# A change to a kernel

A Trainium2 kernel in Tile for eight cores. Each change is traced through the code before it is run; then its result is given, and at the end why.

## The inputs

From the reference program:

~~~python
kernel_name = 'mk_seq_preln_d1_jaxref_r8_ee496f'
~~~

The reference program's inputs, by name, type and shape, before any split over the cores:

~~~text
L0_attn_x: bfloat16 [1, 2048, 256]
L0_attn_Wq: bfloat16 [256, 256]
L0_attn_bq: bfloat16 [256]
L0_attn_Wk: bfloat16 [256, 64]
L0_attn_bk: bfloat16 [64]
L0_attn_Wv: bfloat16 [256, 64]
L0_attn_bv: bfloat16 [64]
L0_attn_Wo: bfloat16 [256, 256]
L0_attn_bo: bfloat16 [256]
L0_ffn_gate_w: bfloat16 [64, 256]
L0_ffn_experts_w1: bfloat16 [64, 176, 256]
L0_ffn_experts_w2: bfloat16 [64, 256, 176]
L0_ffn_shared_gate_up: bfloat16 [704, 256]
L0_ffn_shared_down: bfloat16 [256, 352]
~~~

## The kernel

This version passes the check below.

~~~python
import numpy as np
import ml_dtypes
import concourse.bass as bass
import concourse.tile as tile
from concourse import mybir
F32 = mybir.dt.float32
BF = mybir.dt.bfloat16
I32 = mybir.dt.int32
ACT = mybir.ActivationFunctionType
ALU = mybir.AluOpType
AX = mybir.AxisListType
NEG = -1.0e30
EPS = 1e-5
SHIFT = 66.0
SH = ("core_a", "core_b", "hbm")
def input_shard_spec():
    return {
        "L0_ffn_experts_w1": (SH, None, None),
        "L0_ffn_experts_w2": (SH, None, None),
    }
def _tables():
    freqs = 10000.0 ** (-(np.arange(0, 256, 2, dtype=np.float32) / np.float32(256)))
    freqs = freqs[:8].astype(np.float32)
    tab = np.zeros((8, 128, 514), np.float32)
    msk = np.zeros((8, 128, 384), np.float32)
    p = np.arange(128)
    d = p % 32
    isk = d >= 16
    m = (d % 16) // 2
    r = p % 32
    sgn = np.where(d % 2 == 0, -1.0, 1.0)
    for c in range(8):
        t = (8 * np.arange(256) + c).astype(np.float32)
        ang = (t[None, :] * freqs[m][:, None]).astype(np.float32)
        tab[c, :, 0:256] = np.where(isk[:, None], np.cos(ang), 1.0)
        tab[c, :, 256:512] = np.where(isk[:, None], np.sin(ang) * sgn[:, None], 0.0)
        tab[c, :, 512] = isk
        tab[c, :, 513] = d == 0
        ck = np.repeat(np.arange(8), 32)
        ik = np.tile(np.arange(32), 8)
        msk[c, :, 0:256] = np.where(
            (8 * ik + ck)[None, :] > (8 * r + c)[:, None], NEG, 0.0)
        ck = np.repeat(np.arange(8), 16)
        ik = np.tile(np.arange(16), 8)
        msk[c, :, 256:384] = np.where(
            ((8 * ik + ck)[None, :] > (8 * r + c)[:, None]) & (r < 16)[:, None], NEG, 0.0)
    fix = np.zeros((128, 128 + 128 + 64), np.float32)
    fix[:, 0:128] = np.eye(128)
    fix[:, 128:256] = (r[:, None] == (np.arange(128) % 32)[None, :])
    fix[:, 256:320] = (r[:, None] == (np.arange(64) % 16)[None, :])
    return tab, msk.astype(ml_dtypes.bfloat16), fix.astype(ml_dtypes.bfloat16)
SWAP = [i ^ 1 for i in range(32)]
SUMS = [16 + (i % 16) for i in range(32)]
CH = [128, 128, 96]
PIECES = [(0, 2), (2, 4), (4, 8), (8, 11)]
def kernel(tc, ins, outs):
    nc = tc.nc
    V, S, G, T, Y = nc.vector, nc.scalar, nc.gpsimd, nc.tensor, nc.sync
    x_in = ins["L0_attn_x"]
    out = outs[0]
    tab_np, msk_np, fix_np = _tables()
    tab_d = nc.inline_tensor(tab_np.reshape(1024, 514), name="tabs")
    msk_d = nc.inline_tensor(msk_np.reshape(1024, 384), name="masks")
    fix_d = nc.inline_tensor(fix_np, name="fixed")
    with tc.sbuf_pool(name="const", bufs=1) as cp, \
            tc.sbuf_pool(name="work", bufs=2) as wp, \
            tc.psum_pool(name="psS", bufs=2) as psS, \
            tc.psum_pool(name="psP", bufs=2) as psP, \
            tc.psum_pool(name="psY", bufs=1) as psY, \
            tc.psum_pool(name="psV", bufs=1) as psV:
        def big(dtype=F32, shape=(128, 2, 512)):
            return psS.tile(list(shape), dtype, name="S", tag="S")
        def ph_(dtype=F32, shape=(128, 512)):
            return psP.tile(list(shape), dtype, name="P", tag="P")
        def one(dtype=F32, shape=(128, 512)):
            return psP.tile(list(shape), dtype, name="M", tag="P")
        pid = Y.partition_id()
        xt = cp.tile([128, 2, 256], BF, name="xt")
        xv = x_in[0].rearrange("(a p c) h -> p a c h", a=2, p=128, c=8)
        Y.dma_start(out=xt[:].unsqueeze(2), in_=xv[:, :, bass.ds(pid, 1), :])
        wk0 = cp.tile([128, 2, 64], BF, name="wk0")
        wv0 = cp.tile([128, 2, 64], BF, name="wv0")
        wq0 = cp.tile([128, 2, 256], BF, name="wq0")
        fix = cp.tile([128, 320], BF, name="fix")
        S.dma_start(out=fix[:], in_=fix_d[:, :])
        S.dma_start(out=wk0[:], in_=ins["L0_attn_Wk"].rearrange("(k p) n -> p k n", p=128))
        S.dma_start(out=wv0[:], in_=ins["L0_attn_Wv"].rearrange("(k p) n -> p k n", p=128))
        S.dma_start(out=wq0[:], in_=ins["L0_attn_Wq"].rearrange("(k p) n -> p k n", p=128))
        tab = cp.tile([128, 514], F32, name="tab")
        Y.dma_start(out=tab[:], in_=tab_d[bass.ds(pid * 128, 128), :])
        msk = cp.tile([128, 384], BF, name="msk")
        Y.dma_start(out=msk[:], in_=msk_d[bass.ds(pid * 128, 128), :])
        w1r = cp.tile([128, 11, 256], BF, name="w1r", tag="R1")
        w1v = ins["L0_ffn_experts_w1"].rearrange("e i h -> (e i) h").rearrange("(p u) h -> p u h", u=11)
        Y.dma_start(out=w1r[:], in_=w1v)
        w2r = cp.tile([128, 2, 8, 176], BF, name="w2r", tag="R2")
        w2v = ins["L0_ffn_experts_w2"].rearrange("e (k p) i -> p k e i", p=128)
        for k in range(2):
            Y.dma_start(out=w2r[:, k], in_=w2v[:, k])
        wo = cp.tile([128, 4, 256], BF, name="wo")
        gwr = cp.tile([64, 256], BF, name="gwr")
        sur = cp.tile([128, 6, 256], BF, name="sur")
        sdr = cp.tile([128, 2, 352], BF, name="sdr")
        gu = ins["L0_ffn_shared_gate_up"]
        ident = fix[:, 0:128]
        oh1 = fix[:, 128:256]
        oh2 = fix[:, 256:320]
        wrm = cp.tile([128, 512], BF, name="wrm")
        V.memset(wrm[:], 0.0)
        wkv = cp.tile([128, 2, 4, 32], BF, name="wkv")
        wq = cp.tile([128, 2, 4, 4, 32], BF, name="wq")
        V.memset(wq[:], 0.0)
        bkv = cp.tile([128, 4, 32], BF, name="bkv")
        V.memset(bkv[:], 0.0)
        bq = cp.tile([128, 4, 4, 32], BF, name="bq")
        V.memset(bq[:], 0.0)
        ones = cp.tile([128, 256], BF, name="ones")
        V.memset(ones[:], 1.0)
        cst = cp.tile([128, 4], F32, name="cst")
        V.memset(cst[:, 0:1], 0.0)
        V.memset(cst[:, 1:2], -SHIFT)
        V.memset(cst[:, 2:4], -0.5)
        S.dma_start(out=bkv[0:1, :, 16:32], in_=ins["L0_attn_bk"].rearrange("(g d) -> g d", g=4).unsqueeze(0))
        S.dma_start(out=bkv[0:1, :, 0:16], in_=ins["L0_attn_bv"].rearrange("(g d) -> g d", g=4).unsqueeze(0))
        bqs = cp.tile([1, 256], BF, name="bqs")
        S.dma_start(out=bqs[:], in_=ins["L0_attn_bq"][:].unsqueeze(0))
        G.tensor_copy(out=bq[0:1, :, :, 16:32], in_=bqs[:].rearrange("o (g h d) -> o h g d", g=4, h=4))
        S.preload_act_table_set("exp_and_others")
        G.memset(wo[:], 0.0)
        V.tensor_copy(out=wkv[:, :, :, 0:16], in_=wv0[:].rearrange("p k (g d) -> p k g d", g=4))
        V.tensor_copy(out=wkv[:, :, :, 16:32], in_=wk0[:].rearrange("p k (g d) -> p k g d", g=4))
        for k in range(2):
            V.tensor_copy(out=wq[:, k, :, :, 16:32], in_=wq0[:, k, :].rearrange("p (g h d) -> p h g d", g=4, h=4))
        def warm(n):
            mw = big()[:, 0]
            for i in range(n):
                T.matmul(mw, lhsT=wrm[:, 0:128], rhs=wrm[:], start=True, stop=True)
        for g in range(4):
            Y.dma_start(out=wo[32 * g:32 * g + 16, :, :],
                        in_=ins["L0_attn_Wo"][64 * g:64 * g + 64, :].rearrange("(h d) n -> d h n", d=16))
        Y.dma_start(out=wo[16:32, 0, :], in_=ins["L0_attn_bo"][:].unsqueeze(0).broadcast_to([16, 256]))
        Y.dma_start(out=gwr[:], in_=ins["L0_ffn_gate_w"][:, :])
        for half in range(2):
            base = 352 * half
            Y.dma_start(out=sur[:, 3 * half:3 * half + 2, :],
                        in_=gu[base:base + 256, :].rearrange("(k p) h -> p k h", p=128))
            Y.dma_start(out=sur[0:96, 3 * half + 2, :], in_=gu[base + 256:base + 352, :])
        Y.dma_start(out=sdr[:], in_=ins["L0_ffn_shared_down"].rearrange("(k p) i -> p k i", p=128))
        esel = cp.tile([64, 64, 16], BF, name="esel")
        G.tensor_copy(out=esel[:], in_=ident[0:64, 0:64].unsqueeze(2).broadcast_to([64, 64, 16]))
        def layernorm(srcs, dsts, tag):
            n = len(srcs)
            st = wp.tile([128, n, 6], F32, name="lnst", tag=f"lnst{tag}")
            mv = wp.tile([128, n, 2], F32, name="lnmv", tag=f"lnmv{tag}")
            rs = wp.tile([128, 2, n], F32, name="lnrs", tag=f"lnrs{tag}")
            for i in range(n):
                V.bn_stats(out=st[:, i], in_=srcs[i])
            for i in range(n):
                V.bn_aggr(out=mv[:, i], in_=st[:, i])
            V.tensor_scalar_add(out=rs[:, 0], in0=mv[:, :, 1], scalar1=EPS)
            G.tensor_tensor(out=rs[:, 1], in0=rs[:, 0], in1=cst[:, 2:2 + n], op=ALU.pow)
            for i in range(n):
                V.tensor_scalar(out=dsts[i], in0=srcs[i], scalar1=mv[:, i, 0:1], scalar2=rs[:, 1, i:i + 1],
                                op0=ALU.subtract, op1=ALU.mult)
        groups = [list(range(8))]
        kvm = cp.tile([128, 256], BF, name="kvm")
        kva = cp.tile([128, 8, 256], BF, name="kva")
        wpk = cp.tile([128, 11, 512], BF, name="wpk")
        wall = [cp.tile([128, 8, 512 * (e - s)], BF, name=f"wall{s}") for s, e in PIECES]
        ym = [cp.tile([128, 256], BF, name=f"ym{a}") for a in range(2)]
        ya = [cp.tile([128, 8, 256], BF, name=f"ya{a}") for a in range(2)]
        NP = len(PIECES)
        with tc.collective(replica_groups=groups,
                           shared_outs=[kva[:]] + [w[:] for w in wall] + [y[:] for y in ya],
                           sems=3 + NP) as cc, tc.manual_schedule(engines={mybir.EngineType.PE}):
            if True:
                warm(18)
                xn = cp.tile([128, 2, 256], BF, name="xn", tag="XN")
                xT = cp.tile([128, 2, 256], BF, name="xT")
                layernorm([xt[:, 0, :], xt[:, 1, :]], [xn[:, 0, :], xn[:, 1, :]], "0")
                pt = one(BF, (128, 2, 2, 128))
                for a in range(2):
                    for k in range(2):
                        T.transpose(pt[:, k, a, :], xn[:, a, 128 * k:128 * k + 128], ident)
                V.tensor_copy(out=xT[:], in_=pt[:].rearrange("p k a t -> p k (a t)"))
                cosT, sinT = tab[:, 0:256], tab[:, 256:512]
                pkv = one(F32, (128, 256))[:]
                for k in range(2):
                    T.matmul(pkv, lhsT=wkv[:, k].rearrange("p g d -> p (g d)"), rhs=xT[:, k, :],
                             start=(k == 0), stop=False)
                T.matmul(pkv, lhsT=bkv[:].rearrange("p g d -> p (g d)"), rhs=ones[:], start=False, stop=True)
                t0 = wp.tile([128, 256], F32, name="t0", bufs=1)
                t1 = wp.tile([128, 256], F32, name="t1", bufs=1)
                V.stream_shuffle(out=t1[:], in_=pkv, mask=SWAP)
                V.tensor_tensor(out=t0[:], in0=pkv, in1=cosT, op=ALU.mult)
                V.tensor_tensor(out=t1[:], in0=t1[:], in1=sinT, op=ALU.mult)
                V.tensor_tensor(out=kvm[:], in0=t0[:], in1=t1[:], op=ALU.add)
                cc.remote_dma_broadcast_einops(kva[:], kvm[:], remote_sem=cc.sems[0],
                                               repeat="R p f -> S p R f")
                cc.wait_inc(cc.sems[0], 16, acquire=[kva[:]])
                q1 = cp.tile([128, 8, 4, 32], BF, name="q1")
                q2 = cp.tile([128, 8, 4, 32], BF, name="q2")
                def qproj(a):
                    pq = ph_()[:] if a == 0 else psY.tile([128, 512], F32, name="pq1", tag="Y")[:]
                    q0a = wp.tile([128, 4, 128], F32, name="q0a", tag="hb", bufs=2)
                    q0b = wp.tile([128, 4, 128], F32, name="q0b", tag="hb", bufs=2)
                    sl = slice(128 * a, 128 * a + 128)
                    pq3 = pq.rearrange("p (h t) -> p h t", h=4)
                    for h in range(4):
                        for k in range(2):
                            T.matmul(pq3[:, h, :], lhsT=wq[:, k, h].rearrange("p g d -> p (g d)"),
                                     rhs=xT[:, k, sl], start=(k == 0), stop=False)
                        T.matmul(pq3[:, h, :], lhsT=bq[:, h].rearrange("p g d -> p (g d)"),
                                 rhs=ones[:, 0:128], start=False, stop=True)
                    cosb = cosT[:, sl].unsqueeze(1).broadcast_to([128, 4, 128])
                    sinb = sinT[:, sl].unsqueeze(1).broadcast_to([128, 4, 128])
                    V.stream_shuffle(out=q0b[:].rearrange("p h t -> p (h t)"), in_=pq, mask=SWAP)
                    V.tensor_tensor(out=q0a[:], in0=pq3, in1=cosb, op=ALU.mult)
                    V.tensor_tensor(out=q0b[:], in0=q0b[:], in1=sinb, op=ALU.mult)
                    V.tensor_tensor(out=q1[:, 4 * a:4 * a + 4].rearrange("p b h i -> p h b i"),
                                    in0=q0a[:].rearrange("p h (b i) -> p h b i", b=4),
                                    in1=q0b[:].rearrange("p h (b i) -> p h b i", b=4), op=ALU.add)
                qproj(0)
                def w1t(o, u0, n):
                    for i in range(n):
                        for k in range(2):
                            T.transpose(o[:, i, 128 * k:128 * k + 128], w1r[:, u0 + i, 128 * k:128 * k + 128], ident)
                def w2t(o, u0, n):
                    for i in range(n):
                        for k in range(2):
                            T.transpose(o[:, i, 256 + 128 * k:384 + 128 * k],
                                        w2r[:, k].rearrange("p e (r u) -> p (e r) u", u=11)[:, :, u0 + i], ident)
                wA = big(BF, (128, 4, 512))
                w1t(wA, 0, 4)
                w2t(wA, 0, 4)
                S.copy(wpk[:, 0:2, :], wA[:, 0:2, :])
                S.copy(wpk[:, 2:4, :], wA[:, 2:4, :])
            def wsend(i):
                us, ue = PIECES[i]
                cc.remote_dma_broadcast_einops(wall[i][:], wpk[:, us:ue, :].rearrange("p u f -> p (u f)"),
                                               remote_sem=cc.sems[1 + i], repeat="R p f -> S p R f")
                cc.wait_inc(cc.sems[1 + i], 16, acquire=[wall[i][:]])
            def wlate(u0):
                n = min(2, 11 - u0)
                o = (psY if u0 % 4 == 0 else psV).tile([128, 2, 512], BF, name="wl", tag="Y" if u0 % 4 == 0 else "pv")
                w1t(o, u0, n)
                w2t(o, u0, n)
                S.copy(wpk[:, u0:u0 + n, :], o[:, 0:n, :])
            wsend(0)
            wsend(1)
            kau = cp.tile([128, 16, 8, 16], BF, name="kau")
            vau = cp.tile([128, 16, 4, 32], BF, name="vau")
            vre = cp.tile([128, 16, 8, 16], BF, name="vre", tag="R3")
            mpad = cp.tile([128, 8, 4, 32], BF, name="mpad")
            G.memset(mpad[:], 0.0)
            G.memset(vau[:], 1.0)
            kv5 = kva[:].rearrange("p c (j i) -> p j c i", i=16)
            p1n = {"n": 0, "y": False}
            def p1_step(b, g):
                ck, ni = (8, 32) if b == 0 else (1, 32 * b + 32)
                p1n["n"] += 1
                if p1n["n"] % 3 == 0 and p1n["y"]:
                    mb = psY.tile([128, 512], F32, name="mY", tag="Y")
                else:
                    mb = one()
                r = slice(32 * g, 32 * g + 32)
                o = mb[:, 0:ck * ni].rearrange("p (c i) -> p c i", c=ck)
                T.matmul(o, lhsT=q1[r, b].rearrange("p h i -> p (h i)"), rhs=kva[r, 0:ck, 0:ni],
                         start=True, stop=False)
                T.matmul(o[:, :, ni - 32:ni], lhsT=oh1[r, :],
                         rhs=msk[r, 0:32 * ck].rearrange("p (c i) -> p c i", c=ck),
                         start=False, stop=True)
                V.tensor_reduce(out=mpad[:, b, g, 0:1], in_=mb[:, 0:ck * ni], axis=AX.X, op=ALU.max, negate=True)
            def p1_fin(b):
                mt = one(BF, (128, 128))
                T.transpose(mt[:], mpad[:, b].rearrange("p g d -> p (g d)"), ident)
                V.tensor_tensor(out=q2[:, b], in0=mt[:].rearrange("p (h i) -> p h i", h=4),
                                in1=q1[:, b], op=ALU.add)
            def p1_steps(b):
                return [lambda g=g: p1_step(b, g) for g in range(4)] + [lambda: p1_fin(b)]
            on = cp.tile([128, 4, 256], BF, name="on")
            sr = cp.tile([128, 2, 4, 128], F32, name="sr", tag="R3")
            pvs = {}
            def qk(b, js, gp, bias):
                nj = 2 * b + 2
                s2 = big()
                pb = wp.tile([128, 2, 512], BF, name="pb", tag="pb", bufs=6)
                n = 0
                for jj, j in enumerate(js):
                    lh = j == nj - 1
                    w = 64 if lh else 128
                    for gg in range(2):
                        r = slice(64 * gp + 32 * gg, 64 * gp + 32 * gg + 32)
                        qs = q2[r, b, :, 16:32] if lh else q2[r, b]
                        T.matmul(s2[:, gg, 128 * jj:128 * jj + w].rearrange("p (h i) -> p h i", h=4),
                                 lhsT=kau[r, j].rearrange("p c i -> p (c i)"), rhs=qs,
                                 start=True, stop=(j < nj - 2))
                    if j >= nj - 2:
                        for gg in range(2):
                            r = slice(64 * gp + 32 * gg, 64 * gp + 32 * gg + 32)
                            o = s2[:, gg, 128 * jj:128 * jj + w]
                            o = o if lh else o.rearrange("p (h i) -> p h i", h=4)[:, :, 0:16]
                            rh = oh2[r, :] if lh else oh2[r, :].rearrange("p (h i) -> p h i", h=4)
                            T.matmul(o, lhsT=msk[r, 256:384], rhs=rh, start=False, stop=True)
                    n += w
                S.activation(pb[:, :, 0:n], s2[:, :, 0:n], ACT.Exp, bias=bias)
                return pb
            def pvmm(b, js, pbs):
                nj = 2 * b + 2
                if js[0] == 0:
                    pvs[b] = psV.tile([128, 256], F32, name="pv", tag="pv")
                pv = pvs[b][:, 0:128]
                for jj, j in enumerate(js):
                    lh = j == nj - 1
                    w = 64 if lh else 128
                    for g in range(4):
                        o = pv[32 * g:32 * g + 32, :]
                        o = o.rearrange("p (h i) -> p h i", h=4)[:, :, 16:32] if lh else o
                        rh = pbs[g // 2][:, g % 2, 128 * jj:128 * jj + w]
                        rh = rh.rearrange("p (h i) -> p h i", h=4) if lh else rh
                        T.matmul(o, lhsT=vau[:, j, g, :], rhs=rh, start=(j == 0), stop=lh,
                                 skip_group_check=True)
                if js[-1] == nj - 1:
                    bb = b % 4
                    pc = wp.tile([128, 128], F32, name="pvc")
                    V.tensor_copy(out=pc[:], in_=pv)
                    V.stream_shuffle(out=sr[:, 0, bb], in_=pc[:], mask=SUMS)
                    V.reciprocal(out=sr[:, 1, bb], in_=sr[:, 0, bb])
                    G.tensor_tensor(out=on[:, :, 32 * b:32 * b + 32], in0=pc[:].rearrange("p (h i) -> p h i", h=4),
                                    in1=sr[:, 1, bb].rearrange("p (h i) -> p h i", h=4), op=ALU.mult)
            x2 = cp.tile([128, 2, 256], F32, name="x2")
            xn2 = cp.tile([128, 2, 256], BF, name="xn2", tag="XN")
            xT2 = cp.tile([128, 2, 256], BF, name="xT2")
            cbs = cp.tile([128, 8, 256], BF, name="cbs")
            suT = cp.tile([128, 2, 704], BF, name="suT")
            sdT = cp.tile([128, 3, 256], BF, name="sdT")
            gT = cp.tile([128, 2, 64], BF, name="gT")
            def post(a, scale):
                sl = slice(128 * a, 128 * a + 128)
                pa = one(F32, (128, 256))[:]
                for h in range(4):
                    T.matmul(pa, lhsT=on[:, h, sl], rhs=wo[:, h, :], start=(h == 0), stop=(h == 3))
                V.tensor_tensor(out=x2[:, a, :], in0=pa, in1=xt[:, a, :], op=ALU.add)
                layernorm([x2[:, a, :]], [xn2[:, a, :]], f"p{a}")
                yield 2
                p2 = one(BF, (128, 2, 128))[:]
                for k in range(2):
                    T.transpose(p2[:, k, :], xn2[:, a, 128 * k:128 * k + 128], ident)
                V.tensor_copy(out=xT2[:, :, sl], in_=p2)
                yield 0
                pl = one(F32, (128, 64))[:]
                for k in range(2):
                    T.matmul(pl, lhsT=xT2[:, k, sl], rhs=gT[:, k, :], start=(k == 0), stop=(k == 1))
                lg = wp.tile([128, 64], F32, name="lg")
                V.tensor_copy(out=lg[:], in_=pl)
                t8 = wp.tile([128, 8], F32, name="t8")
                V.max(out=t8[:], in_=lg[:])
                nm = wp.tile([128, 1], F32, name="nm")
                V.tensor_scalar_mul(out=nm[:], in0=t8[:, 0:1], scalar1=-1.0)
                ex = wp.tile([128, 64], F32, name="ex")
                S.activation(ex[:], lg[:], ACT.Exp, bias=nm[:])
                cu = wp.tile([128, 64], F32, name="cu")
                sm = wp.tile([128, 2], F32, name="sm")
                V.scalar_tensor_tensor(out=cu[:], in0=lg[:], scalar=t8[:, 5:6], in1=ex[:],
                                       op0=ALU.is_ge, op1=ALU.mult, accum_out=sm[:, 0:1])
                V.reciprocal(out=sm[:, 1:2], in_=sm[:, 0:1])
                cb = wp.tile([128, 64], BF, name="cb")
                V.tensor_scalar(out=cb[:], in0=cu[:], scalar1=sm[:, 1:2], scalar2=scale, op0=ALU.mult, op1=ALU.mult)
                yield 2
                pc_ = one(BF, (128, 128))
                T.transpose(pc_[0:64, :], cb[:], ident)
                cT = wp.tile([64, 128], BF, name="cT")
                V.tensor_copy(out=cT[:], in_=pc_[0:64, :])
                yield 1
                for hf in range(2):
                    pc = one(F32, (128, 4, 128))
                    for g in range(4):
                        e0 = 8 * (4 * hf + g)
                        T.matmul(pc[:, g, :], lhsT=esel[:, e0:e0 + 8, :].rearrange("p e r -> p (e r)"), rhs=cT[:],
                                 start=True, stop=True)
                    V.tensor_copy(out=cbs[:, 4 * hf:4 * hf + 4, sl], in_=pc[:])
            def wsl(g, u):
                i = [k for k, (s, e) in enumerate(PIECES) if s <= u < e][0]
                o = 512 * (u - PIECES[i][0])
                return wall[i][:, g, o:o + 512]
            yps = [None, None]
            started = [False, False]
            def down(a, lhs, rhs, last=False):
                T.matmul(yps[a], lhsT=lhs, rhs=rhs, start=not started[a], stop=last, skip_group_check=True)
                started[a] = True
            def shared_up(a):
                sl = slice(128 * a, 128 * a + 128)
                hs = wp.tile([128, 3, 128], BF, name="hss", bufs=1)
                pg = [ph_()[:], ph_()[:]]
                for half in range(2):
                    for q in range(3):
                        n = CH[q]
                        o = 352 * half + 128 * q
                        for k in range(2):
                            T.matmul(pg[half][0:n, 128 * q:128 * q + 128], lhsT=suT[:, k, o:o + n],
                                     rhs=xT2[:, k, sl], start=(k == 0), stop=(k == 1))
                for (p, c0, c1) in ((128, 0, 256), (96, 256, 384)):
                    sg = wp.tile([128, 384], F32, name="sg", bufs=1)
                    h3 = hs[:].rearrange("p q t -> p (q t)")
                    if a == 0:
                        S.activation(sg[0:p, c0:c1], pg[0][0:p, c0:c1], ACT.Tanh, scale=0.5)
                        V.scalar_tensor_tensor(out=sg[0:p, c0:c1], in0=sg[0:p, c0:c1], scalar=1.0,
                                               in1=pg[0][0:p, c0:c1], op0=ALU.add, op1=ALU.mult)
                        V.tensor_tensor(out=h3[0:p, c0:c1], in0=sg[0:p, c0:c1], in1=pg[1][0:p, c0:c1], op=ALU.mult)
                    else:
                        S.activation(sg[0:p, c0:c1], pg[0][0:p, c0:c1], ACT.Silu)
                        V.scalar_tensor_tensor(out=h3[0:p, c0:c1], in0=sg[0:p, c0:c1], scalar=2.0,
                                               in1=pg[1][0:p, c0:c1], op0=ALU.mult, op1=ALU.mult)
                def fin():
                    for q in range(3):
                        n = CH[q]
                        down(a, hs[0:n, q, :], sdT[0:n, q, :])
                return fin
            def ffn_up(a, u, g0, ng, ph):
                sl = slice(128 * a, 128 * a + 128)
                ph3 = ph.rearrange("p (g t) -> p g t", g=ng)
                for i in range(ng):
                    w = wsl(g0 + i, u)
                    for k in range(2):
                        T.matmul(ph3[:, i, :], lhsT=w[:, 128 * k:128 * k + 128], rhs=xT2[:, k, sl],
                                 start=(k == 0), stop=(k == 1))
                if ng == 8:
                    hc = wp.tile([128, ng, 128], BF, name="hc8", tag="pb", bufs=6)
                    hd = wp.tile([128, ng, 128], BF, name="hd8", tag="pb", bufs=6)
                else:
                    hc = wp.tile([128, ng, 128], BF, name="hc", bufs=3)
                    hd = wp.tile([128, ng, 128], BF, name="hd", bufs=2)
                if a == 0:
                    hb = wp.tile([128, ng, 128], F32, name="hb", tag="hb", bufs=2)
                    S.activation(hb[:, 0:ng], ph3, ACT.Tanh, scale=0.5)
                    V.scalar_tensor_tensor(out=hd[:, 0:ng], in0=hb[:, 0:ng], scalar=1.0, in1=ph3,
                                           op0=ALU.add, op1=ALU.mult)
                else:
                    S.activation(hd[:, 0:ng], ph3, ACT.Silu)
                V.tensor_tensor(out=hc[:, 0:ng], in0=hd[:, 0:ng], in1=cbs[:, g0:g0 + ng, sl], op=ALU.mult)
                def fin(last=False):
                    for i in range(ng):
                        down(a, hc[:, i, :], wsl(g0 + i, u)[:, 256:512], last and i == ng - 1)
                return fin
            def keys(h, E):
                E.tensor_scalar(out=kau[:, 8 * h:8 * h + 8], in0=kv5[:, 8 * h:8 * h + 8], scalar1=tab[:, 512:513],
                                scalar2=tab[:, 513:514], op0=ALU.mult, op1=ALU.add)
            def vtrans(h):
                pv_ = ph_(BF, (128, 8, 128))[:]
                for j in range(8):
                    T.transpose(pv_[:, j, :], vre[:, 8 * h + j].rearrange("p c i -> p (c i)"), ident)
                V.tensor_copy(out=vau[:, 8 * h:8 * h + 8, :, 0:16],
                              in_=pv_.rearrange("p j (g d) -> p j g d", g=4)[:, :, :, 0:16])
            def shared_prep1():
                for k in range(2):
                    o_ = ph_(BF, (128, 1024))
                    for q in range(6):
                        n = CH[q % 3]
                        o = 352 * (q // 3) + 128 * (q % 3)
                        T.transpose(o_[:, o:o + n], sur[0:n, q, 128 * k:128 * k + 128], ident[0:n, 0:n])
                    S.copy(suT[:, k, :], o_[:, 0:704])
            def shared_prep2():
                o_ = ph_(BF, (128, 1024))
                for q in range(3):
                    n = CH[q]
                    for k in range(2):
                        T.transpose(o_[0:n, 256 * q + 128 * k:256 * q + 128 * k + 128],
                                    sdr[:, k, 128 * q:128 * q + n], ident)
                for k in range(2):
                    T.transpose(o_[:, 768 + 64 * k:832 + 64 * k], gwr[:, 128 * k:128 * k + 128], ident[0:64, 0:64])
                V.tensor_scalar_mul(out=sdT[:, 0:2, :], in0=o_[:, 0:512].rearrange("p (q n) -> p q n", q=2),
                                    scalar1=0.5)
                V.tensor_scalar_mul(out=sdT[0:96, 2, :], in0=o_[0:96, 512:768], scalar1=0.5)
                V.tensor_copy(out=gT[:], in_=o_[:, 768:896].rearrange("p (k n) -> p k n", k=2))
                G.tensor_scalar_mul(out=wo[:], in0=wo[:], scalar1=1.0 / 16.0)
            def wl(u0, send=None):
                wlate(u0)
                if send is not None:
                    wsend(send)
            wlate(4)
            wlate(6)
            wsend(2)
            f3 = p1_steps(3)
            f3[0]()
            f3[1]()
            keys(0, V)
            G.tensor_copy(out=vre[:, 0:8], in_=kv5[:, 0:8])
            keys(1, G)
            G.tensor_copy(out=vre[:, 8:16], in_=kv5[:, 8:16])
            wlate(8)
            f3[2]()
            f3[3]()
            wlate(10)
            wsend(3)
            f3[4]()
            qproj(1)
            p1n["y"] = True
            def pairs(bs):
                return [(b, list(range(j0, min(j0 + 4, 2 * b + 2)))) for b in bs for j0 in range(0, 2 * b + 2, 4)]
            work0, work1 = pairs((3, 2, 1, 0)), pairs((7, 6, 5, 4))
            work = work0 + work1
            ffn0 = [(u, 4 * h) for u in range(11) for h in range(2)]
            pend = []
            def ffn0_step():
                if ffn0:
                    u, g0 = ffn0.pop(0)
                    pend.append(ffn_up(0, u, g0, 4, ph_()[:]))
                if len(pend) > 2 or (pend and not ffn0):
                    pend.pop(0)()
            side, order = [], (2, 1, 0, 7, 6, 5, 4)
            fin = None
            need = {}
            for bb in order:
                st_ = p1_steps(bb)
                side.append(st_[0])
                if fin is not None:
                    side.append(fin[1])
                    need[fin[0]] = len(side)
                side += st_[1:4]
                fin = (bb, st_[4])
            side.append(fin[1])
            need[fin[0]] = len(side)
            sd = {"n": 0}
            def advance(upto):
                while sd["n"] < min(upto, len(side)):
                    side[sd["n"]]()
                    sd["n"] += 1
            gens = {}
            def start_post():
                p1n["y"] = False
                yps[0] = psY.tile([128, 256], F32, name="y0", tag="Y")[:]
                gens[0] = post(0, 0.5)
                next(gens[0])
            def step_post():
                next(gens[0], None)
            tasks = {0: [lambda: vtrans(0)], 9: [lambda: vtrans(1)], 10: [shared_prep1],
                     11: [shared_prep2], 15: [start_post], 18: [step_post], 19: [step_post], 22: [step_post],
                     23: [step_post], 24: [lambda: pend.append(shared_up(0))]}
            hist = []
            hold = 6
            hp = 0
            for i, (b, js) in enumerate(work):
                if js[0] == 0 and b in need:
                    advance(need[b])
                pbs = []
                for gp in range(2):
                    pbs.append(qk(b, js, gp, cst[:, 1:2]))
                    for f in tasks.get(hp, []):
                        f()
                    advance(sd["n"] + (2 if hp < 12 else 1))
                    if hp > 24 and len(ffn0) > hold:
                        ffn0_step()
                    hp += 1
                hist.append((b, js, pbs))
                if len(hist) > 1:
                    pvmm(*hist.pop(0))
            ffn0_step()
            while hist:
                pvmm(*hist.pop(0))
            ffn0_step()
            for n in post(1, 1.0):
                for _ in range(n):
                    ffn0_step()
            while ffn0 or pend:
                ffn0_step()
            yps[1] = psV.tile([128, 256], F32, name="y1", tag="pv")[:]
            ov = out[0].rearrange("(a p c) h -> p a c h", a=2, p=128, c=8)
            def send(a):
                V.tensor_tensor(out=ym[a][:], in0=yps[a], in1=x2[:, a, :], op=ALU.add)
                cc.remote_dma_broadcast_einops(ya[a][:], ym[a][:], remote_sem=cc.sems[1 + NP + a],
                                               repeat="R p f -> S p R f")
                cc.wait_inc(cc.sems[1 + NP + a], 16, acquire=[ya[a][:]])
                Y.dma_start(out=ov[:, a], in_=ya[a][:])
            send(0)
            pend.append(shared_up(1))
            for u in range(11):
                if u % 3 == 2:
                    for g0 in (0, 4):
                        pend.append(ffn_up(1, u, g0, 4, ph_()[:]))
                else:
                    pend.append(ffn_up(1, u, 0, 8, big()[:].rearrange("p a b -> p (a b)")))
                while len(pend) > 2:
                    pend.pop(0)()
            while pend:
                f = pend.pop(0)
                f(True) if not pend else f()
            send(1)
~~~

## The check

Each version is built for the chip and then run in the instruction-level simulator with its race detector on. The run must end, and the outputs must be finite and agree with the reference within bounds. A version can fail by a data race, a semaphore race, a deadlock, NaN or inf, wrong values, a read of memory that it has not written, or a refusal by the build. The simulator fills memory that was never written with NaN and refuses most reads of bytes that still belong to an earlier tile. Tile gives a tile its slot at its first write; tiles of one tag take their slots in the order in which the code first writes them, while other ready work may be reordered; a deadlock over slots is found when the kernel is built.

## Change 1, to the kernel above

~~~diff
--- before.py
+++ after.py
@@ -52,6 +52,8 @@
 SWAP = [i ^ 1 for i in range(32)]
 SUMS = [16 + (i % 16) for i in range(32)]
 CH = [128, 128, 96]
+BIG = 1.0e30
+ENGS = [mybir.EngineType.PE, mybir.EngineType.Activation, mybir.EngineType.DVE, mybir.EngineType.Pool]
 PIECES = [(0, 2), (2, 4), (4, 8), (8, 11)]
 def kernel(tc, ins, outs):
     nc = tc.nc
@@ -281,6 +283,8 @@
             on = cp.tile([128, 4, 256], BF, name="on")
             sr = cp.tile([128, 2, 4, 128], F32, name="sr", tag="R3")
             pvs = {}
+            ext = cp.tile([128, 2, 128], F32, name="ext")
+            G.memset(ext[:], 0.0)
             def qk(b, js, gp, bias):
                 nj = 2 * b + 2
                 s2 = big()
@@ -328,6 +332,82 @@
                     V.reciprocal(out=sr[:, 1, bb], in_=sr[:, 0, bb])
                     G.tensor_tensor(out=on[:, :, 32 * b:32 * b + 32], in0=pc[:].rearrange("p (h i) -> p h i", h=4),
                                     in1=sr[:, 1, bb].rearrange("p (h i) -> p h i", h=4), op=ALU.mult)
+                    G.tensor_tensor(out=ext[:], in0=ext[:], in1=sr[:, :, bb], op=ALU.add)
+            def flag():
+                em = wp.tile([128, 1], F32, name="em", bufs=1)
+                V.tensor_reduce(out=em[:], in_=ext[:].rearrange("p a f -> p (a f)"), axis=AX.X, op=ALU.max)
+                ok = wp.tile([128, 1], BF, name="ok", bufs=1)
+                V.tensor_scalar(out=ok[:], in0=em[:], scalar1=BIG, scalar2=None, op0=ALU.is_lt)
+                pf = one(F32, (128, 1))
+                T.matmul(pf[0:1, :], lhsT=ok[:], rhs=ones[:, 0:1], start=True, stop=True)
+                fi = wp.tile([1, 1], I32, name="fi", bufs=2)
+                V.tensor_scalar(out=fi[:], in0=pf[0:1, :], scalar1=127.5, scalar2=None, op0=ALU.is_lt)
+                return nc.values_load(
+                    fi[0:1, 0:1],
+                    skip_runtime_bounds_check_because="is_lt writes 0 or 1, and the value is only compared with 0")
+            def exact(b0, b1):
+                with tc.For_i(b0, b1, 1) as b:
+                    stg = wp.tile([128, 1024], BF, name="stg", tag="hb", bufs=2)
+                    qs, ks, kj, vj, qm = stg[:, 0:128], stg[:, 128:384], stg[:, 384:512], stg[:, 512:640], stg[:, 640:768]
+                    V.tensor_copy(out=qs, in_=q1[:, bass.ds(b, 1)].rearrange("p o h i -> p (o h i)"))
+                    mx = wp.tile([128, 2, 4], F32, name="mx", bufs=1)
+                    def rowmax(kb, slot, diag):
+                        V.tensor_copy(out=ks.rearrange("p (c i) -> p c i", c=8), in_=kva[:, :, bass.ds(kb * 32, 32)])
+                        for g in range(4):
+                            r = slice(32 * g, 32 * g + 32)
+                            mb = one()
+                            T.matmul(mb[:, 0:256], lhsT=qs[r], rhs=ks[r], start=True, stop=not diag)
+                            if diag:
+                                T.matmul(mb[:, 0:256], lhsT=oh1[r, :], rhs=msk[r, 0:256], start=False, stop=True)
+                            V.tensor_reduce(out=mx[:, slot, g:g + 1], in_=mb[:, 0:256], axis=AX.X, op=ALU.max)
+                    rowmax(b, 0, True)
+                    with tc.For_i(0, b, 1) as kb:
+                        rowmax(kb, 1, False)
+                        V.tensor_tensor(out=mx[:, 0], in0=mx[:, 0], in1=mx[:, 1], op=ALU.max)
+                    V.tensor_scalar_mul(out=mpad[:, 0, :, 0], in0=mx[:, 0], scalar1=-1.0)
+                    mt = one(BF, (128, 128))
+                    T.transpose(mt[:], mpad[:, 0].rearrange("p g d -> p (g d)"), ident)
+                    V.tensor_tensor(out=qm, in0=mt[:], in1=qs, op=ALU.add)
+                    pvt = (psY if b0 == 1 else psV).tile([128, 256], F32, name="pvx", tag="Y" if b0 == 1 else "pv")
+                    pv = pvt[:, 0:128]
+                    T.matmul(pv, lhsT=wrm[:, 0:128], rhs=wrm[:, 0:128], start=True, stop=False, skip_group_check=True)
+                    def keyblock(j, half):
+                        V.tensor_copy(out=kj, in_=kau[:, bass.ds(j, 1)].rearrange("p o c i -> p (o c i)"))
+                        V.tensor_copy(out=vj, in_=vau[:, bass.ds(j, 1)].rearrange("p o g d -> p (o g d)"))
+                        for gp in range(2):
+                            s2 = big()
+                            pb = stg[:, 768:1024].rearrange("p (g n) -> p g n", g=2)
+                            for gg in range(2):
+                                r = slice(64 * gp + 32 * gg, 64 * gp + 32 * gg + 32)
+                                T.matmul(s2[:, gg, 0:128], lhsT=kj[r],
+                                         rhs=qm[r], start=True, stop=(half is None))
+                            if half is not None:
+                                for gg in range(2):
+                                    r = slice(64 * gp + 32 * gg, 64 * gp + 32 * gg + 32)
+                                    T.matmul(s2[:, gg, 0:128].rearrange("p (h i) -> p h i", h=4)[:, :, 16 * half:16 * half + 16],
+                                             lhsT=msk[r, 256:384],
+                                             rhs=oh2[r, :].rearrange("p (h i) -> p h i", h=4), start=False, stop=True)
+                            S.activation(pb, s2[:, :, 0:128], ACT.Exp, bias=cst[:, 0:1])
+                            for gg in range(2):
+                                g = 2 * gp + gg
+                                o = pv[32 * g:32 * g + 32, :].rearrange("p (h i) -> p h i", h=4)
+                                rh = pb[:, gg].rearrange("p (h i) -> p h i", h=4)
+                                c = slice(16 if half == 1 else 0, 32)
+                                T.matmul(o[:, :, c], lhsT=vj[:, 32 * g:32 * g + 32],
+                                         rhs=rh[:, :, c], start=False, stop=(half == 1), skip_group_check=True)
+                    with tc.For_i(0, b * 2, 1) as j:
+                        keyblock(j, None)
+                    keyblock(b * 2, 0)
+                    keyblock(b * 2 + 1, 1)
+                    pc = wp.tile([128, 128], F32, name="pvc")
+                    V.tensor_copy(out=pc[:], in_=pv)
+                    V.stream_shuffle(out=sr[:, 0, 0], in_=pc[:], mask=SUMS)
+                    V.reciprocal(out=sr[:, 1, 0], in_=sr[:, 0, 0])
+                    G.tensor_tensor(out=on[:, :, bass.ds(b * 32, 32)], in0=pc[:].rearrange("p (h i) -> p h i", h=4),
+                                    in1=sr[:, 1, 0].rearrange("p (h i) -> p h i", h=4), op=ALU.mult)
+            def guard(b0, b1):
+                with tc.If(flag() != 0):
+                    exact(b0, b1)
             x2 = cp.tile([128, 2, 256], F32, name="x2")
             xn2 = cp.tile([128, 2, 256], BF, name="xn2", tag="XN")
             xT2 = cp.tile([128, 2, 256], BF, name="xT2")
@@ -351,15 +431,15 @@
                 pl = one(F32, (128, 64))[:]
                 for k in range(2):
                     T.matmul(pl, lhsT=xT2[:, k, sl], rhs=gT[:, k, :], start=(k == 0), stop=(k == 1))
-                lg = wp.tile([128, 64], F32, name="lg")
+                lg = wp.tile([128, 64], F32, name="lg", bufs=1)
                 V.tensor_copy(out=lg[:], in_=pl)
                 t8 = wp.tile([128, 8], F32, name="t8")
                 V.max(out=t8[:], in_=lg[:])
                 nm = wp.tile([128, 1], F32, name="nm")
                 V.tensor_scalar_mul(out=nm[:], in0=t8[:, 0:1], scalar1=-1.0)
-                ex = wp.tile([128, 64], F32, name="ex")
+                ex = wp.tile([128, 64], F32, name="ex", bufs=1)
                 S.activation(ex[:], lg[:], ACT.Exp, bias=nm[:])
-                cu = wp.tile([128, 64], F32, name="cu")
+                cu = wp.tile([128, 64], F32, name="cu", bufs=1)
                 sm = wp.tile([128, 2], F32, name="sm")
                 V.scalar_tensor_tensor(out=cu[:], in0=lg[:], scalar=t8[:, 5:6], in1=ex[:],
                                        op0=ALU.is_ge, op1=ALU.mult, accum_out=sm[:, 0:1])
@@ -528,6 +608,7 @@
             gens = {}
             def start_post():
                 p1n["y"] = False
+                guard(1, 4)
                 yps[0] = psY.tile([128, 256], F32, name="y0", tag="Y")[:]
                 gens[0] = post(0, 0.5)
                 next(gens[0])
@@ -558,6 +639,7 @@
             while hist:
                 pvmm(*hist.pop(0))
             ffn0_step()
+            guard(4, 8)
             for n in post(1, 1.0):
                 for _ in range(n):
                     ffn0_step()
~~~

### Trace

**1. Hunks.**
- Constants: `BIG` and `ENGS`; `ENGS` has no reader.
- `ext`: a new const tile [128,2,128] F32, zeroed on Pool.
- `pvmm`: a Pool add of `sr[:, :, bb]` into `ext` at each block's end.
- `flag`: tiles `em`, `ok`, `fi`, a PSUM tile of tag P, a matmul and a register load.
- `exact` and `guard`: runtime If and For_i; tiles of tags hb, P, S, Y or pv, plus `mx`; writes to `mpad[:, 0]`, `sr[:, :, 0]` and `on`.
- `post`: `lg`, `ex`, `cu` go from two slots to one.
- Calls: `guard(1, 4)` in `start_post`, and `guard(4, 8)` after the attention drain.

**2. SBUF space.** Do 1024 B of `ext` still fit? Bytes per partition, with 32 B padding.
- Const, first part: xt 1024, wk0 and wv0 512, wq0 1024, fix 640, tab 2080, msk 768, w1r 5632, w2r 5632, wo 2048, gwr 512, sur 3072, sdr 1408 = 24352.
- wrm 1024, wkv 512, wq 2048, bkv 256, bq 1024, ones 512, cst 32, bqs 512, esel 2048 bring 32320.
- kvm 512, kva 4096, wpk 11264, wall 90112, ym 1024, ya 8192 bring 147520.
- XN 1024, xT 1024, q1 and q2 4096, kau and vau 8192, R3 4096, mpad 2048, on 2048, x2 2048, xT2 1024, cbs 4096, suT 2816, sdT 1536, gT 256 bring 181824.
- Work: layernorm 640, t0 and t1 2048, hb 4096, pb 12288, pvc 1024, lg, ex, cu 1536, t8, nm, sm 192, cb 256, cT 512, hss 768, sg 1536, hc 3072, hd 2048 = 30016.

The old total is 211840. The Trainium skill's SBUF page leaves about 208 KiB, about 212,800 B, after the descriptor scratch. The change adds 1024 + em 32 + ok 32 + fi 64 + mx 32 = 1184 and frees 768, so 212256. That leaves about 550 B. Without the three `bufs=1` edits it would be 213024, about 200 B over, which explains those edits. `stg` is 1024 × 2 = 2048 B, equal to the hb slot.

**3. Single slots for `lg`, `ex`, `cu`.** Does `post(1)` meet a held slot? `post(0)` is advanced at hp 15, 18, 19, 22 and 23. It has four yields, so the fifth `next` ends it, well before `post(1)`. The last reader of all three is the `scalar_tensor_tensor` in the same stage. No cycle.

**4. Accumulating `ext`.** `G.memset(ext[:], 0.0)` writes all bytes first. `sr[:, :, bb]` has both halves written by the shuffle and the reciprocal just above. Every column of `pv` is written by the j=0 matmuls, and `SUMS` gives each partition its group's sum. For b+4 the overwrite of `sr[:, 0, bb]` must follow the Pool add; these are tracked tile accesses. `sr` shares R3 with `vre`, whose last read is `vtrans(1)` at hp 9. Pool's new add simply waits behind the reciprocal, as the `on` multiply does. Does another wait close a loop? `vre` is filled by the Pool copies written before that, and `vtrans` needs only PE and DVE. No.

**5. Does the flag read as zero?** Exponentials are shifted by 66 below the maximum of a visible key subset. That maximal key contributes about exp(-66) = 2.2e-29, so a reciprocal is at most about 4.6e28, apart from bf16 rounding of the maximum. Four blocks give at most 1.8e29, eight 3.7e29, below `BIG` unless the rounding error nears one unit of exponent. Sums large enough to reach 1e30 would need scores about 130 above the subset maximum. Then `ok` is 1 on 128 partitions, the matmul gives 128, and `is_lt` 127.5 writes 0. An inf compares false, giving at most 127 and a flag of 1. Even a spurious flag only selects the exact path. The matmul is [128,1] by [128,1] into `pf[0:1, :]`, and DVE reads that one written word. The operands are legal, and Pool touches no PSUM.

**6. First guard's position.** Work0 has 2+2+1+1 = 6 items, so hp 12 and 13 are item 6, 14 and 15 item 7. `hist` was popped at i=6, so `pvmm` of item 5 (b=0) is issued before hp 15. Blocks 3, 2, 1, 0 are therefore complete in `on[:, :, 0:128]` and in `ext`. The guard rewrites blocks 1 to 3 before `post(0)` reads `on`. Block 0's `p1_step` already used all eight chunks, so its omission is sound.

Does `mpad[:, 0]` clash? `need[0]` forces `p1_fin(0)` before b=0's `qk`, at hp 10. Later side steps use `mpad[:, 7]`, `[:, 6]`, `[:, 5]`, `[:, 4]`.

**7. PSUM slots inside the If.** At hp 15 tag Y held `mY`, `pq1` or `wl` tiles, all with their readers already written. `pvx` takes Y, then `yps[0]`, whose first write is a `down` after hp 24. At the second guard `yps[0]` is live in Y, and `b0 == 4` selects psV, tag pv, whose block-4 tile was copied to `pc` when `hist` drained. `yps[1]` comes later. Tags S and P hold tiles whose ACT or DVE readers precede the guard: pending `fin` closures read only SBUF `hc` and wall tiles. Item 7's `pb` tiles stay in their ring, which `exact` never allocates from. No slot is held by a later release.

**8. Loop body, traced as if taken.** b=1: `qs` copies `q1[:, 1]`; `rowmax(b, 0, True)` uses columns 32..63 of each chunk with the diagonal mask; the inner loop runs kb=0. Keys j=0,1 unmasked, j=2 masked for queries 0..15, j=3 for 16..31, matching `qk`. b=3: j runs 0..5, then 6 and 7. b=7: 0..13, then 14 and 15, inside 16. Dynamic offsets occur only on DVE and Pool operands; matmul operands are fixed staging slices.

`pv` is opened by one zero matmul over all 128 partitions with `start=True`, and the rest add. The Trainium skill's PSUM page has a start clear bits over the bank and quadrants written, and no other start hits that bank. Row tiles: `s2[:, gg]` puts each gg in its own bank, and the mask matmul uses the same row group as its score, so two row tiles never share a bank of one `s2` tile.

**9. Control flow with the collective.** Could a conditional block unbalance semaphores? Every `remote_dma_broadcast_einops` and `wait_inc` lies outside the If; all three kv and wall sends precede the first guard, and `send` follows the second. A core may take the branch alone without peers waiting inside it. With the flag at 0 the body is skipped, and branch bookkeeping is generated. How the builder treats `values_load`, `For_i` with a runtime end, and If under a manual PE schedule is not shown in the printed lines.

**10. Weighing.** The numerical path with normal inputs is unchanged. Space fits by about 550 B. The riskiest new access is `pvx` in a one-slot PSUM tag inside a runtime block; `tag="Y" if b0 == 1 else "pv"` closes it, since each tag is free at its guard. The residual risk is a refusal by the builder of the control flow, or a synchronisation fault around the branch. The forecast is a pass.

Verdict before the run: it passes the check (chance of passing: 73 in 100).

### Result

The version passed the check.

## Why change 1 passed

A near version deadlocked:

~~~text
concourse.bass_interp.DeadlockException: Deadlock detected!
Tile stg_865 (needed by I-852, BassTileConditionalBlock from kernel.py::409) is waiting for a slot of tag 'pb' of pool 'work' (bufs=6); only 4 of that tag's slots are held (by pb_768, pb_783, pb_812, pb_827), but this control-flow block can't start until as many are free as its body uses.
If the tiles on a line above must be live at the same time, raise bufs= for their tag or give some of them another tag.
Core 0, ins I-1002, InstMatmult from kernel.py::422 deadlocked waiting for instruction I-999, InstTensorTensor from kernel.py::406 to complete in instruction I-1002
[cut]
~~~

From that version to this one (the hunks that bear on the fault; one other is left out):

~~~diff
--- before.py
+++ after.py
@@ -348,5 +348,5 @@
             def exact(b0, b1):
                 with tc.For_i(b0, b1, 1) as b:
-                    stg = wp.tile([128, 1024], BF, name="stg", tag="pb", bufs=6)
+                    stg = wp.tile([128, 1024], BF, name="stg", tag="hb", bufs=2)
                     qs, ks, kj, vj, qm = stg[:, 0:128], stg[:, 128:384], stg[:, 384:512], stg[:, 512:640], stg[:, 640:768]
                     V.tensor_copy(out=qs, in_=q1[:, bass.ds(b, 1)].rearrange("p o h i -> p (o h i)"))
@@ -377,5 +377,5 @@
                         for gp in range(2):
                             s2 = big()
-                            pb = wp.tile([128, 2, 512], BF, name="pb", tag="pb", bufs=6)
+                            pb = stg[:, 768:1024].rearrange("p (g n) -> p g n", g=2)
                             for gg in range(2):
                                 r = slice(64 * gp + 32 * gg, 64 * gp + 32 * gg + 32)
@@ -388,9 +388,9 @@
                                              lhsT=msk[r, 256:384],
                                              rhs=oh2[r, :].rearrange("p (h i) -> p h i", h=4), start=False, stop=True)
-                            S.activation(pb[:, :, 0:128], s2[:, :, 0:128], ACT.Exp, bias=cst[:, 0:1])
+                            S.activation(pb, s2[:, :, 0:128], ACT.Exp, bias=cst[:, 0:1])
                             for gg in range(2):
                                 g = 2 * gp + gg
                                 o = pv[32 * g:32 * g + 32, :].rearrange("p (h i) -> p h i", h=4)
-                                rh = pb[:, gg, 0:128].rearrange("p (h i) -> p h i", h=4)
+                                rh = pb[:, gg].rearrange("p (h i) -> p h i", h=4)
                                 c = slice(16 if half == 1 else 0, 32)
                                 T.matmul(o[:, :, c], lhsT=vj[:, 32 * g:32 * g + 32],
~~~

The easiest place to break is the slots that `exact`'s body needs when `start_post` runs at hp 15. `tasks` fire after the second `qk` of item 7, while `hist` still holds item 6. Four `pb` tiles therefore await `pvmm` calls written after the guard, and PE is manually scheduled.

In the near version `stg` and the body's `pb` both came from tag `pb`. Its message names `stg_865`, the conditional block, and four held tiles (`pb_768` to `pb_827`; four is what items 6 and 7 hold by the code), leaving two of six free. The rule, from the message, is that the block cannot start until as many slots are free as its body uses. How many that is is not printed, but it is more than two, since the block waited with two free; the body writes one `stg` and, over three `keyblock` calls, six `pb` tiles. The block waits for readers that are written behind it, and on PE they stand behind the matmul of `post` that waits for the block's write of `on`.

Here `stg` has `tag="hb", bufs=2`, and `pb = stg[:, 768:1024]...` needs no slot. At hp 15 the `hb` users are the `q0a`/`q0b` tiles, whose readers are in `qproj`, written earlier; `ffn0_step` starts only at `hp > 24`. At the second guard the `hb` readers are the `scalar_tensor_tensor` instructions inside `ffn_up`, already written, and the `fin` closures read `hc`. So no slot depends on a later instruction. Whether the run took the branch is not printed.

On a chip. No chip run of this version is shown, and a pass in the simulator leaves that open.

The trace in hindsight. Step 7 decided it: `exact` takes nothing from the `pb` ring, and live tags have earlier readers. It lists Y, pv, S and P but never tests `hb`, the tag `stg` uses; step 2 checks only its size. It also mentions only item 7's `pb` tiles, though item 6's are held too. Step 1's list of the tiles in `exact` omits `pvc`, and step 7 does not test that tag either; its earlier tiles are last read by the Pool multiply in `pvmm`, already written at each guard.

Step 3 is false: "The last reader of all three is the `scalar_tensor_tensor`". `cu` is read last by the `tensor_scalar` that writes `cb`, in the same stage.

Step 9 is false: "all three kv and wall sends". There are five, one for `kva` and four `wsend` calls.

The space total recounts to 212256. Step 9 left the builder's handling of If and For_i under manual PE scheduling open; the build and run settle that it is accepted.

To carry over. When a conditional block is added between pipelined stages and the readers' engine is manually scheduled, list for every tag its body allocates which tiles are still held by readers written after the block; enough slots must be free without them.
